# A change to a kernel

A Trainium2 kernel in Tile for eight cores. Each change is traced through the code before it is run; then its result is given, and at the end why.

## The inputs

From the reference program:

~~~python
kernel_name = 'mk_seq_postln_d1_jaxref_r4_d46044'
~~~

The reference program's inputs, by name, type and shape, before any split over the cores:

~~~text
L0_attn_x: bfloat16 [32, 512, 256]
L0_attn_Wq: bfloat16 [256, 256]
L0_attn_Wk: bfloat16 [256, 256]
L0_attn_Wv: bfloat16 [256, 256]
L0_attn_Wf1: bfloat16 [256, 32]
L0_attn_Wf2: bfloat16 [32, 256]
L0_attn_Wbeta: bfloat16 [256, 8]
L0_attn_Wog1: bfloat16 [256, 32]
L0_attn_Wog2: bfloat16 [32, 256]
L0_attn_norm_w: bfloat16 [256]
L0_attn_Wo: bfloat16 [256, 256]
L0_ffn_W: bfloat16 [256, 256]
L0_ffn_b: bfloat16 [256]
L0_ffn_lora_down: bfloat16 [4, 100]
L0_ffn_lora_up: bfloat16 [50, 4]
L0_ffn_down_aux: bfloat16 [100, 256]
L0_ffn_up_aux: bfloat16 [256, 50]
~~~

## The kernel

This version passes the check below. Lines that stand in the diff are not repeated here, as marked.

~~~python
import numpy as np
import ml_dtypes
import concourse.bass as bass
from concourse import mybir
BF = mybir.dt.bfloat16
F32 = mybir.dt.float32
OP = mybir.AluOpType
AF = mybir.ActivationFunctionType
AX = mybir.AxisListType
NSEG = 8
E_CLAMP = 8886110.5
def input_shard_spec():
    return {"L0_attn_x": (("core_a", "core_b", "hbm"), None, None)}
def _consts():
    bf = ml_dtypes.bfloat16
    ident = np.eye(128, dtype=np.float32).astype(bf)
    ones_bd = np.kron(np.eye(4, dtype=np.float32), np.ones((32, 32), np.float32)).astype(bf)
    mc = np.zeros((2, 64, 2, 8, 2, 2, 4), np.float32)
    for b in range(2):
        for cp in range(4):
            for cc in range(2):
                base = cp * 16 + cc * 8
                for ty in range(2):
                    for t in range(8):
                        e = t if ty == 1 else t - 1
                        for r in range(8):
                            if e >= 4 and 4 <= r <= e:
                                mc[b, base + r, cc, t, ty, b, cp] = -1.0
                            if e <= 3 and e < r <= 3:
                                mc[b, base + r, cc, t, ty, b, cp] = 1.0
    mc = mc.reshape(128, 256)
    am = np.zeros((4, 2, 8, 2, 2, 8), np.uint32)
    for cc in range(2):
        for t in range(8):
            am[:, cc, : t + 1, :, cc, t] = 1
    am = am.reshape(128, 16)
    cm = np.zeros((4, 2, 16, 2), np.float32)
    cm[:, 0, :, 0] = 1.0
    cm[:, 1, :, 1] = 1.0
    return ident, ones_bd, mc, am, cm.reshape(128, 2)
def _body(tc, ins, outs, exchange=True, dbg=None):
    nc = tc.nc
    x = ins["L0_attn_x"]
    out = outs[0]
    NS = mybir.DependencyInfo(mybir.DependencyClass.NoSync, mybir.DependencyReason.DATA)
    class Bank:
        def __init__(self, t):
            self.t = t
            self.first = None
        def mm(self, o, lhsT, rhs):
            i = nc.tensor.matmul(o, lhsT, rhs, start=self.first is None, stop=True, skip_group_check=True)
            if self.first is None:
                self.first = i
            else:
                tc.add_manual_dep(i.ins, self.first.ins.name, NS, reason="bank start")
            return i
    ident_np, ones_np, mc_np, am_np, cm_np = _consts()
    cm_d = nc.inline_tensor(cm_np, name="c_cm")
    ident_d = nc.inline_tensor(ident_np, name="c_ident")
    ones_d = nc.inline_tensor(ones_np, name="c_ones")
    mc_d = nc.inline_tensor(mc_np, name="c_mc")
    am_d = nc.inline_tensor(am_np, name="c_am")
    from contextlib import ExitStack
    with ExitStack() as es:
        cp_ = es.enter_context(tc.tile_pool(name="const", bufs=1))
        wk = es.enter_context(tc.tile_pool(name="work", bufs=1))
        xp = es.enter_context(tc.tile_pool(name="xin", bufs=5))
        wk2 = es.enter_context(tc.tile_pool(name="work2", bufs=2))
        sm = es.enter_context(tc.tile_pool(name="small", bufs=2))
        gp = es.enter_context(tc.tile_pool(name="pgen", bufs=4, space=bass.MemoryType.PSUM))
        sp = es.enter_context(tc.tile_pool(name="pseq", bufs=1, space=bass.MemoryType.PSUM))
        ident = cp_.tile([128, 128], BF, name="ident")
        ones_bd = cp_.tile([128, 128], BF, name="ones_bd")
        mc = cp_.tile([128, 256], F32, name="mc")
        am = cp_.tile([128, 16], mybir.dt.uint32, name="am")
        cmask = cp_.tile([128, 2], F32, name="cmask")
        xsegs = {}
        def load_x(s):
            xt = xp.tile([128, 2, 256], BF, name="xt")
            xsegs[s] = xt
            for b in range(4):
                nc.sync.dma_start(
                    out=xt[(b % 2) * 64 : (b % 2) * 64 + 64, b // 2, :], in_=x[b, s * 64 : s * 64 + 64, :]
                )
        nc.sync.dma_start(out=ident[:], in_=ident_d[:, :])
        load_x(0)
        wq = cp_.tile([128, 2, 256], BF, name="wq")
        wk_ = cp_.tile([128, 2, 256], BF, name="wk_")
        wv = cp_.tile([128, 2, 256], BF, name="wv")
        wo = cp_.tile([128, 2, 256], BF, name="wo")
        wfg = cp_.tile([128, 2, 64], BF, name="wfg")
        w2 = cp_.tile([64, 256], BF, name="w2")
        wb = cp_.tile([128, 2, 8], BF, name="wb")
        wbe = cp_.tile([128, 2, 8, 32], BF, name="wbe")
        nw = cp_.tile([128, 2], BF, name="nw")
        nc.sync.dma_start(out=wfg[:, :, 0:32], in_=ins["L0_attn_Wf1"][:, :].rearrange("(k p) n -> p k n", p=128))
        nc.sync.dma_start(out=wfg[:, :, 32:64], in_=ins["L0_attn_Wog1"][:, :].rearrange("(k p) n -> p k n", p=128))
        nc.sync.dma_start(out=w2[0:32, :], in_=ins["L0_attn_Wf2"][:, :])
        nc.sync.dma_start(out=w2[32:64, :], in_=ins["L0_attn_Wog2"][:, :])
        nc.sync.dma_start(out=mc[:], in_=mc_d[:, :])
        nc.sync.dma_start(out=wk_[:], in_=ins["L0_attn_Wk"][:, :].rearrange("(k p) n -> p k n", p=128))
        nc.sync.dma_start(out=ones_bd[:], in_=ones_d[:, :])
        nc.sync.dma_start(out=wb[:], in_=ins["L0_attn_Wbeta"][:, :].rearrange("(k p) n -> p k n", p=128))
        nc.sync.dma_start(out=wq[:], in_=ins["L0_attn_Wq"][:, :].rearrange("(k p) n -> p k n", p=128))
        nc.sync.dma_start(out=wv[:], in_=ins["L0_attn_Wv"][:, :].rearrange("(k p) n -> p k n", p=128))
        nc.sync.dma_start(out=am[:], in_=am_d[:, :])
        nc.sync.dma_start(out=cmask[:], in_=cm_d[:, :])
        nc.sync.dma_start(out=wo[:], in_=ins["L0_attn_Wo"][:, :].rearrange("(k p) n -> p k n", p=128))
        with nc.allow_non_contiguous_dma(reason="norm weights on partitions"):
            nc.sync.dma_start(out=nw[:], in_=ins["L0_attn_norm_w"][:].rearrange("(k p) -> p k", p=128))
        load_x(1)
        nc.vector.tensor_copy(wbe[:], wb[:].unsqueeze(3).broadcast_to((128, 2, 8, 32)))
        wbe_f = wbe[:].rearrange("p k h c -> p k (h c)")
        eps6 = cp_.tile([128, 1], F32, name="eps6")
        eps6k = cp_.tile([128, 1], F32, name="eps6k")
        one1 = cp_.tile([128, 1], F32, name="one1")
        nc.vector.memset(eps6[:], 1e-6)
        nc.vector.memset(eps6k[:], 4e-6)
        nc.vector.memset(one1[:], 1.0)
        def zeros(name, shape, n, eng=None):
            ts = []
            for i in range(n):
                t = cp_.tile(shape, BF, name=f"{name}{i}")
                (eng or nc.gpsimd).memset(t[:], 0.0)
                ts.append(t)
            return ts
        vx = zeros("vx", [128, 16, 2, 32], 1, nc.vector)
        tm = zeros("tm", [128, 32, 32], 1, nc.vector)
        ttm = zeros("ttm", [128, 32, 32], 1, nc.vector)
        cbd = zeros("cbd", [128, 4, 32, 32], 1, nc.vector)
        at = zeros("at", [128, 32, 16], 2)
        rsbd = zeros("rsbd", [128, 4, 32, 32], 1)
        tbd = zeros("tbd", [128, 4, 32, 32], 1, nc.vector)
        xrbd = zeros("xrbd", [128, 4, 32, 32], 1)
        ksbd = zeros("ksbd", [128, 4, 32, 32], 1, nc.vector)
        sbd = zeros("sbd", [128, 4, 32, 32], 1)
        wbd = zeros("wbd", [128, 4, 32, 32], 1)
        tbd += zeros("tbdb", [128, 4, 32, 32], 1)
        xrbd += zeros("xrbdb", [128, 4, 32, 32], 1)
        ksbd += zeros("ksbdb", [128, 4, 32, 32], 1)
        for t_ in (tm[0], ttm[0]):
            for i in range(32):
                nc.vector.memset(t_[:, i, i : i + 1], 1.0)
        wet = cp_.tile([128, 2, 256], BF, name="wet")
        wfin = cp_.tile([128, 2, 256], BF, name="wfin")
        ua = cp_.tile([128, 2, 50], BF, name="ua")
        da = cp_.tile([100, 256], BF, name="da")
        ldt = cp_.tile([100, 4], BF, name="ldt")
        lut = cp_.tile([4, 50], BF, name="lut")
        t1 = cp_.tile([4, 256], BF, name="t1")
        t2 = cp_.tile([50, 256], BF, name="t2")
        uat = cp_.tile([50, 256], BF, name="uat")
        brow = cp_.tile([1, 256], BF, name="brow")
        ones1 = cp_.tile([1, 128], BF, name="ones1")
        nwf = cp_.tile([128, 2], F32, name="nwf")
        def setup_ffn():
            nc.sync.dma_start(out=wfin[:], in_=ins["L0_ffn_W"][:, :].rearrange("(k p) n -> p k n", p=128))
            nc.sync.dma_start(out=ua[:], in_=ins["L0_ffn_up_aux"][:, :].rearrange("(k p) n -> p k n", p=128))
            nc.sync.dma_start(out=da[:], in_=ins["L0_ffn_down_aux"][:, :])
            with nc.allow_non_contiguous_dma(reason="small transposed loads"):
                nc.sync.dma_start(out=ldt[:], in_=ins["L0_ffn_lora_down"][:, :].rearrange("r d -> d r"))
                nc.sync.dma_start(out=lut[:], in_=ins["L0_ffn_lora_up"][:, :].rearrange("u r -> r u"))
            nc.sync.dma_start(out=brow[:], in_=ins["L0_ffn_b"][:].rearrange("(o n) -> o n", o=1))
            nc.vector.memset(ones1[:], 1.0)
            p1 = gp.tile([4, 256], F32, name="p1", tag="gen")
            nc.tensor.matmul(p1[:], ldt[:], da[:], start=True, stop=True)
            nc.vector.tensor_copy(t1[:], p1[:])
            p2 = gp.tile([50, 256], F32, name="p2", tag="gen")
            nc.tensor.matmul(p2[:], lut[:], t1[:], start=True, stop=True)
            nc.vector.tensor_copy(t2[:], p2[:])
            p3 = gp.tile([50, 256], BF, name="p3", tag="gen")
            for o in range(2):
                nc.tensor.transpose(p3[:, o * 128 : o * 128 + 128], ua[:, o, :], ident[:])
            nc.vector.tensor_copy(uat[:], p3[:])
            p4 = Bank(gp.tile([128, 2, 256], F32, name="p4", tag="gen"))
            for i in range(2):
                p4.mm(p4.t[:, i, :], t2[:, i * 128 : i * 128 + 128], uat[:])
                for o in range(2):
                    p4.mm(p4.t[:, i, o * 128 : o * 128 + 128], wfin[:, o, i * 128 : i * 128 + 128], ident[:])
            nc.vector.tensor_copy(wet[:], p4.t[:])
            nc.vector.tensor_scalar(nwf[:], nw[:], 0.125, None, OP.mult)
            for g in range(2):
                nc.vector.tensor_scalar(wo[:, g, :], wo[:, g, :], nwf[:, g : g + 1], None, OP.mult)
# ... lines 184 to 283 stand in the diff
            nc.gpsimd.tensor_copy(P8[:], Pt[:, 7:16:8, 1, :])
# ... lines 285 to 332 stand in the diff
                for i in range(8):
                    u = j * 8 + i
                    gbk.mm(gbk.t[:, i, :], bd(cbd[0], u), rq[:, :, u])
                nc.scalar.activation(Nt[:, :, j * 8 : j * 8 + 8].rearrange("p t u -> p u t"), gbk.t[:, :, 0:32], AF.Copy, scale=-1.0)
# ... lines 337 to 342 stand in the diff
            def blk(t, r0, c0, step, n, m):
                a = t[:, r0 : r0 + 1, c0 : c0 + 1]
                return bass.AP(a.tensor, a.offset, [list(a.ap[0]), [step * 33, n], [32, m], [1, m]])
            def blkT(t, r0, c0, step, n, m):
                a = t[:, r0 : r0 + 1, c0 : c0 + 1]
                return bass.AP(a.tensor, a.offset, [list(a.ap[0]), [step * 33, n], [1, m], [32, m]])
            def pts(t, r0, c0, step, n):
                a = t[:, r0 : r0 + 1, c0 : c0 + 1]
                return bass.AP(a.tensor, a.offset, [list(a.ap[0]), [step * 33, n]])
            nc.vector.tensor_copy(pts(T, 1, 0, 2, 16), pts(Ni, 1, 0, 2, 16))
            nc.vector.tensor_copy(pts(TT, 0, 1, 2, 16), pts(Ni, 1, 0, 2, 16))
            tmp = wk.tile([128, 1024], BF, name="tmp")
            Yt = wk.tile([128, 128], BF, name="Yt")
            for m in (2, 4, 8):
                n = 16 // m
# ... lines 358 to 364 stand in the diff
                            a[:, q].unsqueeze(2).broadcast_to((128, m, m, m)),
# ... lines 366 to 378 stand in the diff
                q = slice(32 * h, 32 * h + 32)
                nc.sync.dma_start(out=tbd[pb][q, h], in_=Tt[q])
            XRd = wk.tile([128, 32, 32], BF, name="XRd", tag="nt")
            for j in range(2):
                xb = Bank(gp.tile([128, 16, 32], F32, name="xb", tag="gen"))
                for i in range(16):
                    u = j * 16 + i
                    xb.mm(xb.t[:, i, :], bd(rsbd[0], u), Tt[:, :, u])
                us = slice(j * 16, j * 16 + 16)
                nc.scalar.activation(XRd[:, :, us].rearrange("p t u -> p u t"), xb.t[:], AF.Copy, scale=-1.0)
# ... lines 389 to 504 stand in the diff
                    (recv,) = co.sems
                    n = co.remote_dma_broadcast_einops(
# ... lines 507 to 546 stand in the diff
~~~

## The check

Each version is built for the chip and then run in the instruction-level simulator with its race detector on. The run must end, and the outputs must be finite and agree with the reference within bounds. A version can fail by a data race, a semaphore race, a deadlock, NaN or inf, wrong values, a read of memory that it has not written, or a refusal by the build. The simulator fills memory that was never written with NaN and refuses most reads of bytes that still belong to an earlier tile. Tile gives a tile its slot at its first write; tiles of one tag take their slots in the order in which the code first writes them, while other ready work may be reordered; a deadlock over slots is found when the kernel is built. The race detector takes semaphore waits and drains, with what follows from them, as order. Queue order serves between TensorE's matmuls and transposes, except in the row-tile case below; on another engine it does not order a compute instruction's write after an earlier compute instruction's read, whatever the distance. It also counts as data races, when nothing orders them, two engines on one PSUM bank and 32-partition quadrant, reads included; two matmuls from different row tiles of one tiling mode into one bank and quadrant; and two Pool instructions in which different Q7 cores both read or both write the same 16 partitions, the cores being counted from each operand's start partition. A wait on an engine's compute instruction covers its earlier compute instructions. Most reads of SBUF or PSUM bytes last written under another tensor's name are refused, padding included.

## Change 1, to the kernel above

~~~diff
--- before.py
+++ after.py
@@ -184,100 +184,97 @@
         state = {}
         def bd(t, u):
             return t[:].rearrange("p h x u -> p (h x) u")[:, :, u]
-        last_tab = [None]
-        def tab(i):
-            if last_tab[0] is not None:
-                tc.add_manual_dep(i.ins, last_tab[0].ins.name, NS, reason="table order")
-            last_tab[0] = i
-        def pre_a1(s):
+        def px_transposed(src, name):
+            px = gp.tile([128, 2, 256], BF, name=name, tag="gen")
+            for p in range(2):
+                for h in range(2):
+                    nc.tensor.transpose(px[:, h, p * 128 : p * 128 + 128], src[:, p, h * 128 : h * 128 + 128], ident[:])
+            return px
+        def proj(w, xT):
+            b = Bank(gp.tile([128, 512], F32, name="pp", tag="gen"))
+            bv = b.t[:].rearrange("p (t g n) -> p g n t", g=2, n=16)
+            for g in range(2):
+                for kh in range(2):
+                    b.mm(bv[:, g], w[:, kh, g * 128 : g * 128 + 128], xT[:, kh, :])
+            return b.t
+        def tanh_half(p, name, dt=F32, bufs=2):
+            th = wk.tile([128, 512], dt, name=name, bufs=bufs)
+            nc.scalar.activation(th[:], p[:], AF.Tanh, scale=0.5)
+            return th
+        def silu2(p, th, o, view=lambda t: t):
+            nc.vector.scalar_tensor_tensor(o, view(th[:]), 1.0, view(p[:]), OP.add, OP.mult)
+        def t16(t):
+            return t[:].rearrange("p (t u) -> p t u", t=16)
+        def both(t):
+            return t16(t).unsqueeze(2).broadcast_to((128, 16, 2, 32))
+        def pre_a(s):
             d = state.setdefault(s, {})
             if s + 2 < NSEG:
                 load_x(s + 2)
-            px = gp.tile([128, 2, 256], BF, name="px", tag="gen")
-            for p in range(2):
-                for h in range(2):
-                    nc.tensor.transpose(px[:, h, p * 128 : p * 128 + 128], xsegs[s][:, p, h * 128 : h * 128 + 128], ident[:])
+            px = px_transposed(xsegs[s], "px")
             xT = wk.tile([128, 2, 256], BF, name="xT")
             nc.scalar.copy(xT[:], px[:])
-            def proj(w):
-                b = Bank(gp.tile([128, 512], F32, name="pp", tag="gen"))
-                bv = b.t[:].rearrange("p (t g n) -> p g n t", g=2, n=16)
-                for g in range(2):
-                    for kh in range(2):
-                        b.mm(bv[:, g], w[:, kh, g * 128 : g * 128 + 128], xT[:, kh, :])
-                return b.t
+            yield
             zb = Bank(gp.tile([64, 256], F32, name="zb", tag="gen"))
             for kh in range(2):
                 zb.mm(zb.t[:], wfg[:, kh, :], xT[:, kh, :])
+            pk = proj(wk_, xT)
             zT = wk.tile([64, 256], BF, name="zT")
             nc.vector.tensor_copy(zT[:], zb.t[:])
-            def silu2(w, o, view):
-                p = proj(w)
-                th = wk.tile([128, 512], F32, name="th", bufs=2)
-                tab(nc.scalar.activation(th[:], p[:], AF.Tanh, scale=0.5))
-                nc.vector.scalar_tensor_tensor(o, view(th[:]), 1.0, view(p[:]), OP.add, OP.mult)
+            thk = tanh_half(pk, "th")
+            yield
+            pv = proj(wv, xT)
+            thv = tanh_half(pv, "th")
             k_s = wk.tile([128, 512], BF, name="k_s")
-            silu2(wk_, k_s[:], lambda t: t)
+            silu2(pk, thk, k_s[:])
             ksq = wk.tile([128, 512], BF, name="ksq", tag="sq")
             nc.gpsimd.tensor_tensor(ksq[:], k_s[:], k_s[:], OP.mult)
-            ssb = gp.tile([128, 512], F32, name="ssb", tag="gen")
-            nc.tensor.matmul(ssb[:], ones_bd[:], ksq[:], start=True, stop=True)
-            d["ssb"] = ssb
             fb = Bank(gp.tile([128, 2, 256], F32, name="fb", tag="gen"))
             for p in range(2):
                 fb.mm(fb.t[:, p, :], zT[0:32, p * 128 : p * 128 + 128], w2[0:32, :])
             ef = wk.tile([128, 512], F32, name="ef")
-            tab(nc.scalar.activation(ef[:], fb.t[:].rearrange("p a b -> p (a b)"), AF.Exp, scale=-1.0))
+            nc.scalar.activation(ef[:], fb.t[:].rearrange("p a b -> p (a b)"), AF.Exp, scale=-1.0)
+            yield
+            vxt = vx[0]
+            silu2(pv, thv, vxt[:, :, 1, :], lambda t: t.rearrange("p (t u) -> p t u", t=16))
             nc.vector.tensor_scalar(ef[:], ef[:], E_CLAMP, None, OP.min)
-            d["ef"] = ef
-            pbt = proj(wbe_f)
-            tb = wk.tile([128, 512], BF, name="tb")
-            tab(nc.scalar.activation(tb[:], pbt[:], AF.Tanh, scale=0.5))
+            pbt = proj(wbe_f, xT)
+            tb = tanh_half(pbt, "tb", BF, 1)
+            pq = proj(wq, xT)
+            thq = tanh_half(pq, "th")
             q_s = wk.tile([128, 512], BF, name="q_s")
-            silu2(wq, q_s[:], lambda t: t)
-            vxt = vx[0]
-            silu2(wv, vxt[:, :, 1, :], lambda t: t.rearrange("p (t u) -> p t u", t=16))
-            gb = Bank(gp.tile([128, 512], F32, name="gb", tag="gen"))
-            for g in range(2):
-                gb.mm(gb.t[:, g * 256 : g * 256 + 256], w2[32:64, g * 128 : g * 128 + 128], zT[32:64, :])
-            tg = wk.tile([128, 512], BF, name="tg", bufs=4)
-            tab(nc.scalar.activation(tg[:], gb.t[:], AF.Tanh, scale=0.5))
-            d["tg"] = tg
+            ssb = gp.tile([128, 512], F32, name="ssb", tag="gen")
+            nc.tensor.matmul(ssb[:], ones_bd[:], ksq[:], start=True, stop=True)
+            silu2(pq, thq, q_s[:])
+            yield
+            lf = wk.tile([128, 2, 256], F32, name="lf")
+            nc.scalar.activation(lf[:].rearrange("p a b -> p (a b)"), ef[:], AF.Ln, bias=one1[:])
+            lnk = wk.tile([128, 512], F32, name="lnk")
+            nc.scalar.activation(lnk[:], ssb[:], AF.Ln, bias=eps6k[:])
             Vs = wk.tile([128, 32, 32], BF, name="Vs", bufs=3)
             nc.vector.transpose(Vs[:], vxt[:].rearrange("p t y u -> p u (t y)"))
             d["Vs"] = Vs
-            d.update(k_s=k_s, q_s=q_s, tb=tb)
-        def logs(sa, sp_):
-            if sa is not None:
-                d = state[sa]
-                lf = wk.tile([128, 2, 256], F32, name="lf")
-                tab(nc.scalar.activation(lf[:].rearrange("p a b -> p (a b)"), d["ef"][:], AF.Ln, bias=one1[:]))
-                lnk = wk.tile([128, 512], F32, name="lnk", tag="lnk")
-                tab(nc.scalar.activation(lnk[:], d["ssb"][:], AF.Ln, bias=eps6k[:]))
-                d.update(lf=lf)
-            if sp_ is not None:
-                lny = wk.tile([128, 512], F32, name="lny", tag="lny")
-                tab(nc.scalar.activation(lny[:], state[sp_]["ssy"][:], AF.Ln, bias=eps6[:], scale=1.0 / 2048.0))
-            if sa is not None:
-                rs = wk.tile([128, 512], BF, name="rs")
-                tab(nc.scalar.activation(rs[:], lnk[:], AF.Exp, scale=-0.5))
-                d["rs"] = rs
-            if sp_ is not None:
-                rsy = wk.tile([128, 512], BF, name="rsy")
-                tab(nc.scalar.activation(rsy[:], lny[:], AF.Exp, scale=-0.5))
-                state[sp_]["rsy"] = rsy
-        def pre_a2(s):
-            d = state[s]
-            lf, rs, k_s, q_s, tb = d["lf"], d["rs"], d["k_s"], d["q_s"], d["tb"]
-            Pt = wk.tile([128, 16, 2, 32], BF, name="Pt")
-            It = wk.tile([128, 16, 2, 32], BF, name="It")
+            yield
+            rs = wk.tile([128, 512], BF, name="rs")
+            nc.scalar.activation(rs[:], lnk[:], AF.Exp, scale=-0.5)
+            cbs = []
             for g in range(2):
                 cb = Bank(gp.tile([128, 32, 16], F32, name="cb", tag="gen"))
                 for p in range(2):
                     cb.mm(cb.t[:, :, p * 8 : p * 8 + 8], lf[:, p, g * 128 : g * 128 + 128], mc[:])
+                cbs.append(cb)
+            kn = wk.tile([128, 512], BF, name="kn")
+            nc.vector.tensor_tensor(kn[:], k_s[:], rs[:], OP.mult)
+            yield
+            Pt = wk.tile([128, 16, 2, 32], BF, name="Pt")
+            It = wk.tile([128, 16, 2, 32], BF, name="It")
+            for g in range(2):
                 gs = slice(g * 16, g * 16 + 16)
-                tab(nc.scalar.activation(Pt[:, :, :, gs].rearrange("p t y u -> p (t y) u"), cb.t[:], AF.Exp))
-                tab(nc.scalar.activation(It[:, :, :, gs].rearrange("p t y u -> p (t y) u"), cb.t[:], AF.Exp, scale=-1.0))
+                nc.scalar.activation(It[:, :, :, gs].rearrange("p t y u -> p (t y) u"), cbs[g].t[:], AF.Exp, scale=-1.0)
+                nc.scalar.activation(Pt[:, :, :, gs].rearrange("p t y u -> p (t y) u"), cbs[g].t[:], AF.Exp)
+            kb = wk.tile([128, 512], BF, name="kb")
+            nc.vector.scalar_tensor_tensor(kb[:], tb[:], 1.0, kn[:], OP.add, OP.mult)
+            yield
             I0 = sm.tile([128, 2, 32], BF, name="I0")
             P8 = sm.tile([128, 2, 32], BF, name="P8")
             nc.gpsimd.tensor_copy(I0[:], It[:, 0:16:8, 0, :])
@@ -285,48 +282,47 @@
             D8 = wk2.tile([128, 2, 32], BF, name="D8", bufs=3)
             nc.gpsimd.tensor_tensor(D8[:], P8[:], I0[:], OP.mult)
             d["D8"] = D8
-            kn = wk.tile([128, 512], BF, name="kn")
-            nc.vector.tensor_tensor(kn[:], k_s[:], rs[:], OP.mult)
-            kb = wk.tile([128, 512], BF, name="kb")
-            nc.vector.scalar_tensor_tensor(kb[:], tb[:], 1.0, kn[:], OP.add, OP.mult)
-            def t16(t):
-                return t[:].rearrange("p (t u) -> p t u", t=16)
-            def both(t):
-                return t16(t).unsqueeze(2).broadcast_to((128, 16, 2, 32))
             rq = wk2.tile([128, 48, 32], BF, name="rq")
+            cc_ = wk.tile([128, 32, 32], BF, name="cc_")
+            nc.vector.tensor_tensor(cc_[:].rearrange("p (t y) u -> p t y u", y=2), both(kn), It[:], OP.mult)
             nc.vector.tensor_tensor(rq[:, 0:32, :].rearrange("p (t y) u -> p t y u", y=2), both(kb), Pt[:], OP.mult)
             nc.vector.tensor_tensor(rq[:, 32:48, :], t16(q_s), Pt[:, :, 1, :], OP.mult)
-            cc_ = wk.tile([128, 32, 32], BF, name="cc_")
-            nc.vector.tensor_tensor(cc_[:].rearrange("p (t y) u -> p t y u", y=2), both(kn), It[:], OP.mult)
+            gb = Bank(gp.tile([128, 512], F32, name="gb", tag="gen"))
+            for g in range(2):
+                gb.mm(gb.t[:, g * 256 : g * 256 + 256], w2[32:64, g * 128 : g * 128 + 128], zT[32:64, :])
+            d["tg"] = tanh_half(gb.t, "tg", BF, 4)
+            d["rq"] = rq
+            yield
+            for h in range(4):
+                nc.sync.dma_start(out=cbd[0][32 * h : 32 * h + 32, h], in_=cc_[32 * h : 32 * h + 32])
+            rq0 = wk.tile([128, 32, 32], BF, name="rq0")
             kp = wk.tile([128, 32, 32], BF, name="kp")
             qt = wk2.tile([128, 2, 8, 32], BF, name="qt", bufs=3)
-            rq0 = wk.tile([128, 32, 32], BF, name="rq0")
+            for c in range(2):
+                nc.gpsimd.tensor_tensor(
+                    rq0[:, 16 * c : 16 * c + 16], rq[:, 16 * c : 16 * c + 16], I0[:, c : c + 1].broadcast_to((128, 16, 32)), OP.mult
+                )
+            yield
+            Rs = wk2.tile([128, 32, 32], BF, name="Rs")
+            nc.vector.transpose(Rs[:].rearrange("p c u -> p u c"), rq0[:].rearrange("p t u -> p u t"))
             for c in range(2):
                 nc.gpsimd.tensor_tensor(
                     kp[:, 16 * c : 16 * c + 16], cc_[:, 16 * c : 16 * c + 16], P8[:, c : c + 1].broadcast_to((128, 16, 32)), OP.mult
                 )
+            yield
+            Ks = wk2.tile([128, 32, 32], BF, name="Ks")
+            nc.vector.transpose(Ks[:].rearrange("p c u -> p u c"), kp[:].rearrange("p t u -> p u t"))
+            for c in range(2):
                 nc.gpsimd.tensor_tensor(
                     qt[:, c], rq[:, 32 + 8 * c : 40 + 8 * c], I0[:, c : c + 1].broadcast_to((128, 8, 32)), OP.mult
                 )
-                nc.gpsimd.tensor_tensor(
-                    rq0[:, 16 * c : 16 * c + 16], rq[:, 16 * c : 16 * c + 16], I0[:, c : c + 1].broadcast_to((128, 16, 32)), OP.mult
-                )
             d["qt"] = qt
-            for h in range(4):
-                nc.sync.dma_start(out=cbd[0][32 * h : 32 * h + 32, h], in_=cc_[32 * h : 32 * h + 32])
-            Rs = wk2.tile([128, 32, 32], BF, name="Rs")
-            nc.vector.transpose(Rs[:].rearrange("p c u -> p u c"), rq0[:].rearrange("p t u -> p u t"))
-            Ks = wk2.tile([128, 32, 32], BF, name="Ks")
-            nc.vector.transpose(Ks[:].rearrange("p c u -> p u c"), kp[:].rearrange("p t u -> p u t"))
-            d.update(Rs=Rs, Ks=Ks, rq=rq)
+            d.update(Rs=Rs, Ks=Ks)
+            yield
         def pre_b(s):
             d = state[s]
             pb = s % 2
             rq = d["rq"]
-            for h in range(4):
-                q = slice(32 * h, 32 * h + 32)
-                nc.sync.dma_start(out=rsbd[0][q, h], in_=d["Rs"][q])
-                nc.sync.dma_start(out=ksbd[pb][q, h], in_=d["Ks"][q])
             Nt = wk.tile([128, 32, 32], BF, name="Nt", tag="nt")
             for j in range(4):
                 gbk = Bank(gp.tile([128, 8, 48], F32, name="gbk", tag="gen"))
@@ -337,6 +333,15 @@
                 nc.vector.copy_predicated(
                     at[pb][:, j * 8 : j * 8 + 8, :], am[:].unsqueeze(1).broadcast_to((128, 8, 16)), gbk.t[:, :, 32:48]
                 )
+                if j == 1:
+                    for h in range(4):
+                        q = slice(32 * h, 32 * h + 32)
+                        nc.sync.dma_start(out=rsbd[0][q, h], in_=d["Rs"][q])
+                    yield
+            for h in range(4):
+                q = slice(32 * h, 32 * h + 32)
+                nc.sync.dma_start(out=ksbd[pb][q, h], in_=d["Ks"][q])
+            yield
             Ni = wk.tile([128, 32, 32], BF, name="Ni")
             nc.vector.transpose(Ni[:], Nt[:])
             T, TT = tm[0], ttm[0]
@@ -358,7 +363,7 @@
                 st = 2 * m
                 t4 = tmp[:, 0 : n * m * m * m].rearrange("p (n i k j) -> p n i k j", n=n, i=m, k=m)
                 y3 = Yt[:, 0 : n * m * m].rearrange("p (n k i) -> p n k i", n=n, k=m)
-                def prod(a, b, o, oT=None):
+                def prod(a, b, o):
                     for q in range(n):
                         nc.vector.tensor_tensor(
                             t4[:, q],
@@ -366,13 +371,15 @@
                             b[:, q].unsqueeze(1).broadcast_to((128, m, m, m)),
                             OP.mult,
                         )
-                    t3 = tmp[:, 0 : n * m * m * m].rearrange("p (n i k j) -> p n (i k) j", n=n, i=m, k=m)
                     with nc.allow_low_precision(reason="fp32 sums rounded to bf16 operands"):
-                        nc.vector.tensor_reduce(o, tmp[:, 0 : n * m * m * m].rearrange("p (n i k j) -> p n i k j", n=n, i=m, k=m), AX.X, OP.add)
-                prod(blk(Ni, m, 0, st, n, m), blk(TT, 0, 0, st, n, m), y3.rearrange("p n k i -> p n i k"))
+                        nc.vector.tensor_reduce(o, t4, AX.X, OP.add)
+                prod(blk(Ni, m, 0, st, n, m), blk(TT, 0, 0, st, n, m), y3)
+                if m == 8:
+                    yield
                 prod(blk(T, m, m, st, n, m), y3, blk(T, m, 0, st, n, m))
                 if m < 8:
                     nc.vector.tensor_copy(blkT(TT, 0, m, st, n, m), blk(T, m, 0, st, n, m))
+                yield
             Tt = wk.tile([128, 32, 32], BF, name="Tt")
             nc.vector.transpose(Tt[:], T[:])
             for h in range(4):
@@ -389,116 +396,145 @@
             for h in range(4):
                 q = slice(32 * h, 32 * h + 32)
                 nc.sync.dma_start(out=xrbd[pb][q, h], in_=XRd[q])
+            yield
         def new_Sh():
             return wk2.tile([128, 32, 32], BF, name="Sh")
         cur = {"Sh": new_Sh()}
         nc.vector.memset(cur["Sh"][:, :, 0:8], 0.0)
-        def seq(s):
+        def seq_w0(s, c):
+            d = state[s]
+            wps = Bank(sp.tile([128, 256], F32, name="wps", tag="w", bufs=2))
+            for bg in range(8):
+                u = bg * 4 + c // 2
+                wps.mm(wps.t[:, bg * 32 : bg * 32 + 32], bd(tbd[s % 2], u), d["Vs"][:, u, :])
+            cur["wps"] = wps
+        def seq(s, c):
             d = state[s]
             pb = s % 2
-            oT = Bank(sp.tile([128, 8, 8, 8], F32, name="oT", tag="o", bufs=2))
-            d["oT"] = oT.t
-            for hf in range(2):
-                Sh = cur["Sh"]
-                Wh = wk2.tile([128, 32, 32], BF, name="Wh")
-                for j in range(4):
-                    c = hf * 4 + j
-                    cpi, cc = c // 2, c % 2
-                    S = Sh[:, :, j * 8 : j * 8 + 8]
-                    wps = Bank(sp.tile([128, 256], F32, name="wps", tag="w", bufs=1))
-                    for bg in range(8):
-                        u = bg * 4 + cpi
-                        wps.mm(wps.t[:, bg * 32 : bg * 32 + 32], bd(tbd[pb], u), d["Vs"][:, u, :])
-                    for bg in range(8):
-                        u = bg * 4 + cpi
-                        wps.mm(wps.t[:, bg * 32 : bg * 32 + 32], bd(xrbd[pb], u), S[:, :, bg])
-                    W = Wh[:, :, j * 8 : j * 8 + 8]
-                    nc.scalar.activation(W.rearrange("p v g -> p g v"), wps.t[:].rearrange("p (g v) -> p g v", v=32), AF.Identity, scale=cmask[:, cc : cc + 1])
-                    last = s == NSEG - 1 and c == 7
-                    if last:
-                        break
-                    tmpS = sm.tile([128, 32, 8], F32, name="tmpS")
-                    p8 = d["D8"][:, cc : cc + 1, cpi : 32 : 4]
-                    nc.gpsimd.tensor_tensor(tmpS[:], S, p8.broadcast_to((128, 32, 8)), OP.mult)
-                    sps = Bank(sp.tile([128, 256], F32, name="sps", tag="s", bufs=1))
-                    for bg in range(8):
-                        u = bg * 4 + cpi
-                        sps.mm(sps.t[:, bg * 32 : bg * 32 + 32], bd(ksbd[pb], u), W[:, :, bg])
-                    if j == 3:
-                        cur["Sh"] = new_Sh()
-                        So = cur["Sh"][:, :, 0:8]
-                    else:
-                        So = Sh[:, :, j * 8 + 8 : j * 8 + 16]
-                    nc.vector.tensor_tensor(So, sps.t[:].rearrange("p (g v) -> p v g", v=32), tmpS[:], OP.add)
+            j = c % 4
+            if c == 0:
+                seq_w0(s, c)
+                d["oT"] = Bank(sp.tile([128, 8, 8, 8], F32, name="oT", tag="o", bufs=1))
+            if j == 0:
+                cur["Wh"] = wk2.tile([128, 32, 32], BF, name="Wh")
+            Sh, Wh, wps = cur["Sh"], cur["Wh"], cur["wps"]
+            cpi, cc = c // 2, c % 2
+            S = Sh[:, :, j * 8 : j * 8 + 8]
+            for bg in range(8):
+                u = bg * 4 + cpi
+                wps.mm(wps.t[:, bg * 32 : bg * 32 + 32], bd(xrbd[pb], u), S[:, :, bg])
+            W = Wh[:, :, j * 8 : j * 8 + 8]
+            nc.scalar.activation(
+                W.rearrange("p v g -> p g v"), wps.t[:].rearrange("p (g v) -> p g v", v=32), AF.Identity, scale=cmask[:, cc : cc + 1]
+            )
+            last = s == NSEG - 1 and c == 7
+            if not last:
+                tmpS = sm.tile([128, 32, 8], F32, name="tmpS")
+                p8 = d["D8"][:, cc : cc + 1, cpi : 32 : 4]
+                nc.gpsimd.tensor_tensor(tmpS[:], S, p8.broadcast_to((128, 32, 8)), OP.mult)
+            yield
+            if not last:
+                sps = Bank(sp.tile([128, 256], F32, name="sps", tag="s", bufs=1))
+                for bg in range(8):
+                    u = bg * 4 + cpi
+                    sps.mm(sps.t[:, bg * 32 : bg * 32 + 32], bd(ksbd[pb], u), W[:, :, bg])
+                if j == 3:
+                    cur["Sh"] = new_Sh()
+                    So = cur["Sh"][:, :, 0:8]
+                else:
+                    So = Sh[:, :, j * 8 + 8 : j * 8 + 16]
+                nc.vector.tensor_tensor(So, sps.t[:].rearrange("p (g v) -> p v g", v=32), tmpS[:], OP.add)
+            if c < 7:
+                seq_w0(s, c + 1)
+            if j == 3:
                 for h in range(4):
                     q = slice(32 * h, 32 * h + 32)
                     nc.sync.dma_start(out=sbd[0][q, h], in_=Sh[q])
                     nc.sync.dma_start(out=wbd[0][q, h], in_=Wh[q])
-                for j in range(4):
-                    c = hf * 4 + j
-                    cpi, cc = c // 2, c % 2
-                    for bg in range(8):
-                        u = bg * 4 + cpi
-                        o = oT.t[:, bg, c, :]
-                        oT.mm(o, bd(sbd[0], j * 8 + bg), d["qt"][:, cc, :, u])
-                        oT.mm(o, bd(wbd[0], j * 8 + bg), at[pb][:, u, cc * 8 : cc * 8 + 8])
-        def post1(s):
+        def seq_o(s, c):
+            d = state[s]
+            pb = s % 2
+            oT = d["oT"]
+            j, cpi, cc = c % 4, c // 2, c % 2
+            for bg in range(8):
+                u = bg * 4 + cpi
+                o = oT.t[:, bg, c, :]
+                oT.mm(o, bd(sbd[0], j * 8 + bg), d["qt"][:, cc, :, u])
+                oT.mm(o, bd(wbd[0], j * 8 + bg), at[pb][:, u, cc * 8 : cc * 8 + 8])
+        def lstat(ps, name):
+            st = sm.tile([128, 2, 6], F32, name=f"st{name}")
+            mv = sm.tile([128, 2, 2], F32, name=f"mv{name}")
+            for p in range(2):
+                nc.vector.bn_stats(st[:, p, :], ps[:, p, :])
+                nc.vector.bn_aggr(mv[:, p, :], st[:, p, :])
+            return mv
+        def lrstd(mv, name):
+            vv = sm.tile([128, 2], F32, name=f"vv{name}")
+            rstd = sm.tile([128, 2], F32, name=f"rstd{name}")
+            nb = sm.tile([128, 2], F32, name=f"nb{name}")
+            tn = sm.tile([128, 2], F32, name=f"tn{name}")
+            ti = sm.tile([128, 2], mybir.dt.int32, name=f"ti{name}")
+            e = nc.gpsimd
+            e.tensor_scalar(vv[:], mv[:, :, 1], 1e-5, None, OP.add)
+            e.tensor_scalar(ti[:], vv[:].bitcast(mybir.dt.int32), 1, None, OP.arith_shift_right)
+            e.tensor_scalar(rstd[:].bitcast(mybir.dt.int32), ti[:], -1, 0x5F3759DF, OP.mult, OP.add)
+            for _ in range(3):
+                e.tensor_tensor(tn[:], rstd[:], rstd[:], OP.mult)
+                e.tensor_tensor(tn[:], tn[:], vv[:], OP.mult)
+                e.tensor_scalar(tn[:], tn[:], -0.5, 1.5, OP.mult, OP.add)
+                e.tensor_tensor(rstd[:], rstd[:], tn[:], OP.mult)
+            e.tensor_tensor(nb[:], mv[:, :, 0], rstd[:], OP.mult)
+            e.tensor_scalar(nb[:], nb[:], -1.0, None, OP.mult)
+            return rstd, nb
+        def lapply(ps, o, rstd, nb):
+            for p in range(2):
+                nc.scalar.activation(o[:, p, :], ps[:, p, :], AF.Identity, bias=nb[:, p : p + 1], scale=rstd[:, p : p + 1])
+        def post(s):
             d = state[s]
             y0 = wk2.tile([128, 512], BF, name="y0")
             nc.vector.scalar_tensor_tensor(
-                y0[:], d["tg"][:], 1.0, d["oT"][:].rearrange("p g c t -> p (g c t)"), OP.add, OP.mult
+                y0[:], d["tg"][:], 1.0, d["oT"].t[:].rearrange("p g c t -> p (g c t)"), OP.add, OP.mult
             )
             ysq = wk.tile([128, 512], BF, name="ysq", tag="sq")
             nc.gpsimd.tensor_tensor(ysq[:], y0[:], y0[:], OP.mult)
+            yield
             ssy = gp.tile([128, 512], F32, name="ssy", tag="gen")
             nc.tensor.matmul(ssy[:], ones_bd[:], ysq[:], start=True, stop=True)
-            d.update(y0=y0, ssy=ssy)
-        def post2(s):
-            d = state[s]
-            y0, rsy = d["y0"], d["rsy"]
+            lny = wk.tile([128, 512], F32, name="lny")
+            nc.scalar.activation(lny[:], ssy[:], AF.Ln, bias=eps6[:], scale=1.0 / 2048.0)
+            yield
+            rsy = wk.tile([128, 512], BF, name="rsy")
+            nc.scalar.activation(rsy[:], lny[:], AF.Exp, scale=-0.5)
             yn = wk.tile([128, 512], BF, name="yn")
             nc.vector.tensor_tensor(yn[:], y0[:], rsy[:], OP.mult)
-            def lnorm(ps, o, name):
-                st = sm.tile([128, 2, 6], F32, name=f"st{name}")
-                mv = sm.tile([128, 2, 2], F32, name=f"mv{name}")
-                for p in range(2):
-                    nc.vector.bn_stats(st[:, p, :], ps[:, p, :])
-                    nc.vector.bn_aggr(mv[:, p, :], st[:, p, :])
-                vv = sm.tile([128, 2], F32, name=f"vv{name}")
-                rstd = sm.tile([128, 2], F32, name=f"rstd{name}")
-                tn = sm.tile([128, 2], F32, name=f"tn{name}")
-                ti = sm.tile([128, 2], mybir.dt.int32, name=f"ti{name}")
-                nc.vector.tensor_scalar(vv[:], mv[:, :, 1], 1e-5, None, OP.add)
-                nc.vector.tensor_scalar(ti[:], vv[:].bitcast(mybir.dt.int32), 1, None, OP.arith_shift_right)
-                nc.vector.tensor_scalar(rstd[:].bitcast(mybir.dt.int32), ti[:], -1, 0x5F3759DF, OP.mult, OP.add)
-                for _ in range(3):
-                    nc.vector.tensor_tensor(tn[:], rstd[:], rstd[:], OP.mult)
-                    nc.vector.tensor_tensor(tn[:], tn[:], vv[:], OP.mult)
-                    nc.vector.tensor_scalar(tn[:], tn[:], -0.5, 1.5, OP.mult, OP.add)
-                    nc.vector.tensor_tensor(rstd[:], rstd[:], tn[:], OP.mult)
-                for p in range(2):
-                    nc.vector.tensor_scalar(o[:, p, :], ps[:, p, :], mv[:, p, 0:1], rstd[:, p : p + 1], OP.subtract, OP.mult)
+            yield
             ab = Bank(gp.tile([128, 2, 256], F32, name="ab", tag="gen"))
             for p in range(2):
                 ab.mm(ab.t[:, p, :], ident[:], xsegs[s][:, p, :])
                 for g in range(2):
                     ab.mm(ab.t[:, p, :], yn[:, g * 256 + p * 128 : g * 256 + p * 128 + 128], wo[:, g, :])
+            mv = lstat(ab.t, "a")
+            rstd, nb = lrstd(mv, "a")
+            yield
             x1 = wk2.tile([128, 2, 256], BF, name="x1")
-            lnorm(ab.t, x1, "a")
-            px = gp.tile([128, 2, 256], BF, name="px1", tag="gen")
-            for p in range(2):
-                for h in range(2):
-                    nc.tensor.transpose(px[:, h, p * 128 : p * 128 + 128], x1[:, p, h * 128 : h * 128 + 128], ident[:])
+            lapply(ab.t, x1, rstd, nb)
+            yield
+            px = px_transposed(x1, "px1")
             x1T = wk.tile([128, 2, 256], BF, name="x1T")
             nc.scalar.copy(x1T[:], px[:])
+            yield
             fb = Bank(gp.tile([128, 2, 256], F32, name="ffb", tag="gen"))
             for p in range(2):
                 fb.mm(fb.t[:, p, :], ident[:], x1[:, p, :])
                 fb.mm(fb.t[:, p, :], ones1[:], brow[:])
                 for h in range(2):
                     fb.mm(fb.t[:, p, :], x1T[:, h, p * 128 : p * 128 + 128], wet[:, h, :])
+            mv = lstat(fb.t, "b")
+            rstd, nb = lrstd(mv, "b")
+            yield
             x2 = wk2.tile([128, 2, 256], BF, name="x2")
-            lnorm(fb.t, x2, "b")
+            lapply(fb.t, x2, rstd, nb)
+            yield
             if exchange:
                 every = wk.tile([128, 8, 512], BF, name="every")
                 with tc.collective(replica_groups=[list(range(8))], shared_outs=[every[:]], sems=1) as co:
@@ -507,40 +543,50 @@
                         every[:], x2[:].rearrange("p a b -> p (a b)"), remote_sem=recv, repeat="R p f -> S p R f"
                     )
                     co.wait_inc(recv, 16, acquire=[every[:]])
+                d["every"] = every
+            else:
+                for b in range(4):
+                    nc.sync.dma_start(
+                        out=out[b, s * 64 : s * 64 + 64, :], in_=x2[(b % 2) * 64 : (b % 2) * 64 + 64, b // 2, :]
+                    )
+            yield
+            if exchange:
                 for b in range(2):
                     for p in range(2):
                         nc.sync.dma_start(
                             out=out[2 * p + b : 32 : 4, s * 64 : s * 64 + 64, :].rearrange("r t d -> t r d"),
                             in_=every[b * 64 : b * 64 + 64, :, p * 256 : p * 256 + 256],
                         )
-            else:
-                for b in range(4):
-                    nc.sync.dma_start(
-                        out=out[b, s * 64 : s * 64 + 64, :], in_=x2[(b % 2) * 64 : (b % 2) * 64 + 64, b // 2, :]
-                    )
-        pre_a1(0)
-        logs(0, None)
-        pre_a2(0)
-        pre_b(0)
-        pre_a1(1)
-        logs(1, None)
-        pre_a2(1)
+            yield
+        A_AT = [-3, -2, -1, 0, 1, 2, 3, 4, 5, 6, 7]
+        B_AT = [0, 1, 2, 3, 4, 5, 6]
+        P_AT = [1, 2, 2, 3, 5, 6, 7, 9, 10, 14]
+        O_AT = [4, 4, 5, 5, 8, 8, 9, 9]
+        plan = {}
+        for s in range(NSEG):
+            for stage, at_, base, grp in ((post(s), P_AT, 8 * s + 8, 0), (pre_a(s), A_AT, 8 * s - 16, 1), (pre_b(s), B_AT, 8 * s - 8, 2)):
+                for o in at_:
+                    plan.setdefault(base + o, []).append((grp, s, stage))
+            for c, o in enumerate(O_AT):
+                plan.setdefault(8 * s + o, []).append((-1, s, c))
         setup_ffn()
-        for s in range(NSEG + 1):
-            if s < NSEG:
-                seq(s)
-            if s + 1 < NSEG:
-                pre_b(s + 1)
-            a = s + 2 if s + 2 < NSEG else None
-            p = s - 1 if s >= 1 else None
-            if a is not None:
-                pre_a1(a)
-            if p is not None:
-                post1(p)
-            logs(a, p)
-            if a is not None:
-                pre_a2(a)
-            if p is not None:
-                post2(p)
+        def filler(items):
+            for grp, s, it in items:
+                if grp == -1:
+                    seq_o(s, it)
+                else:
+                    next(it)
+        E = mybir.EngineType
+        with tc.manual_schedule(engines={E.PE, E.Activation, E.DVE, E.Pool, E.SP}):
+            for t in range(min(plan), max(plan) + 1):
+                items = sorted(plan.get(t, []), key=lambda i: i[0])
+                if 0 <= t < 8 * NSEG:
+                    g = seq(t // 8, t % 8)
+                    next(g)
+                    filler([i for i in items if i[0] <= 0])
+                    next(g, None)
+                    filler([i for i in items if i[0] > 0])
+                else:
+                    filler(items)
 def kernel(tc, ins, outs):
     _body(tc, ins, outs)
~~~

### Trace

1. The diff, hunk by hunk.
 - `pre_a1`, `logs` and `pre_a2` become one generator `pre_a` with helpers; the `tab` dependencies go. It touches tag `gen` (4 PSUM banks), `xt` through `load_x(s + 2)`, `vx[0]`, `cbd[0]`, and work tiles.
 - `pre_b` becomes a generator; the `rsbd` and `ksbd` DMAs move to after `j == 1` and after the `j` loop.
 - `prod` loses `oT` and reduces `t4` directly; `y3` replaces its rearranged view.
 - `seq` splits into `seq_w0`, `seq`, `seq_o`; `wps` goes to 2 bufs, `oT` to 1.
 - `lnorm` becomes `lstat`, `lrstd` (Pool) and `lapply` (ScalarE); `post` is a generator around the exchange.
 - The driver becomes a table of slots under `tc.manual_schedule(engines={E.PE, E.Activation, E.DVE, E.Pool, E.SP})`.

2. Do the generators have as many yields as table entries? `pre_a` yields after xT, thk, ef, q_s, Vs, kn, kb, rq, rq0, kp and the last update: 11, and `A_AT` has 11. `pre_b`: two in the gbk part, one for m=2, one for m=4, two for m=8, one at the end: 7, as in `B_AT`. `post` yields 10 times, as in `P_AT`. `seq` yields once and its second call is `next(g, None)`. No StopIteration arises.

3. PSUM banks: gen 4, w 2, s 1, o 1 make 8 of 2 KiB, which fits. Is `gen` ever over four live? Slots mod 8: at 6, `pk` is held while two `xb` come, so 3. At 7, `ffb`, `pk`, `pv` are 3, then `pk` goes before `fb`. At 0, `ffb` and `pv` are held; `pv` is read out before `pbt`, `pq`, `ssb`; then `ffb`, `ssb` and two `gbk` make 4. At 2 and 3, two `cb` and `ab` make 3. Slots come from a free pool, so four suffice in written order.

4. `oT` with one buffer: `oT(s)` is last read by y0 at 8s+9, after `seq_o` of group -1 in that slot; `oT(s+1)` is first written at 8s+12. The early tile() call in `seq` at 8s+8 takes no slot. This one holds.

5. Two- and three-buffer tiles: `Vs` is written at 8s-15 and last read by `seq_w0(s, 7)` at 8s+6, a span under 24 for three buffers. `qt` spans 8s-10 to 8s+9, also under 24. `tg` spans 8s-12 to 8s+9, with four buffers. `Sh` is replaced in the second half of c=3 or 7, and the old one is released by the DMAs just after. All fit.

6. `xt` is in a pool with `bufs=5`, a line the diff does not touch. Who holds the slots? `load_x(0)` and `load_x(1)` run up front. `pre_a(s)` starts at 8s-16-3 = 8s-19 and calls `load_x(s + 2)`: t=-19 loads 2, t=-11 loads 3, t=-3 loads 4, t=5 loads 5. The last read of `xsegs[s]` is `ab.mm(ab.t[:, p, :], ident[:], xsegs[s][:, p, :])`, the fourth `post` stage, at 8s+8+3. For s=0 that is t=11, for s=1 t=19.
 At t=5 the tiles 0, 1, 2, 3, 4 are all still to be read, so all five slots are taken. The write of tile 5 is the sixth.

7. Can that write merely be late? The old driver also had six tiles overlapping in written order: in its iteration s=1, `pre_a1(3)` loads 5 before `post2(0)` reads 0. There the scheduler was free to issue other ready DMAs ahead of the load. Now SP is named in `manual_schedule`, and the builder's own text is not shown; the name and the engine set say that the written order is kept on SP. Under that order the DMAs after t=5 on SP include the `tbd` and `xrbd` writes of `pre_b(1)` at t=6, and the `sbd[0]` and `wbd[0]` writes in the second half of `seq(0, 7)` at t=7.
 `seq_o(0, 4)` at t=8 reads that second `sbd[0]`, as do c=5 to 7. The y0 of `post(0)` at t=9 reads the whole `oT`. Then ysq, ssy, rsy, yn lead to `ab` at t=11, which releases `xt` 0.
 The circle is closed: load 5 waits for `ab` of segment 0; `ab` waits for y0; y0 waits for the `sbd` DMA; the `sbd` DMA stands behind load 5 on SP. No other tile can give a slot, since 1 to 4 are read later still. PE's fixed order adds nothing that would break it.

8. `at[pb]`: two buffers by parity. `pre_b(s+2)` starts at 8(s+2)-8 = 8s+8 and in its first stage copies j=0,1, which is u 0 to 15, into `at[pb]`. `seq_o(s, 6)` and `seq_o(s, 7)` run at 8s+9 and read `at[pb][:, u, ...]` with u = bg*4+3: u = 3, 7, 11, 15 are already overwritten by segment s+2. For s=0 that is t=8 against t=9. Tile orders accesses as traced, so there is no race, but the values belong to another segment. Wrong output would follow if the build got that far.

9. `sbd[0]` and `wbd[0]` have one copy: the c=3 DMAs at 8s+3 precede `seq_o` c=0..3 at 8s+4 and 8s+5; the c=7 DMAs at 8s+7 precede c=4..7 at 8s+8 and 8s+9; the next write is at 8s+11. `cbd[0]` is written at slot 8s-11 and read by `pre_b(s)` at 8s-8 and 8s-7, before the write at 8s-3. These hold.

10. `lrstd` on Pool reads only SBUF tiles `mv`, `vv`, `ti`, `tn`, `rstd`, `nb`, so the no-PSUM rule for GpSimd is kept. `lapply` on ScalarE reads PSUM with [P,1] bias and scale and writes SBUF. The integer magic constant with mult and add was used in the same arithmetic on VectorE; the Trainium skill says VectorE computes integers in fp32, while it gives exact integers on GpSimd only for a 32-bit add; a rounded seed would still be mended by three Newton steps.

11. `y3` is laid out "n k i" while the first product yields (n, i, k): previously its output view was permuted so that y3[n,k,i] held sum for (i,k). Now y3[n,a,b] receives index i=a, k=b, so Y itself is stored rather than its transpose. The consumer `prod(blk(T...), y3, ...)` broadcasts `b[:, q].unsqueeze(1)`, whose rows index k and columns j; whether this is the intended form depends on the operand order, and Y = N·T with `b` as the transposed T needs b[k,j] = Y[j,k]. With m=2, `blk(TT)` is T transposed, so the second product now appears to use Y untransposed, a further source of wrong values.

12. Weighing: the slot cycle of steps 6 and 7 is found when the kernel is built, before any value exists, and comes on every order that keeps SP as written. The stale `at` and the `y3` layout would only show in a run. The forecast is a deadlock over the `xt` slots at `load_x(5)`; wrong values are the second expectation should SP's order be looser.

Verdict before the run: it deadlocks (chance of passing: 5 in 100).

### Result

The version was refused by the build.

~~~text
AssertionError: tensor_scalar on nc.gpsimd: op0=arith_shift_right and op1=bypass must each be one of bypass, add, subtract, mult, max, min, is_equal, is_gt, is_ge, is_le, is_lt, the Pool engine's TENSOR_SCALAR op set (neuron-cc: NCC_IXCG966 "Instruction engine check failed (Pool)"; a bit-vector op pair is a Vector-engine-only form there, NCC_IBIR766). not_equal and the bit-vector ops run on nc.vector.tensor_scalar; divide, pow, mod and abs_max on neither engine's tensor_scalar
~~~

## Trying a fix

The message refuses op0=arith_shift_right with op1=bypass on nc.gpsimd: the Pool set has no shift. In `lrstd` the change set `e = nc.gpsimd`, so the line that fills `ti` went there; `lnorm` had it on VectorE. The build stops at that line. Every other op of `lrstd` is mult or add. The shift must run on VectorE; only that line moves. Three faults of the change stand behind it. `load_x(5)` at t=5 needs a sixth `xt`, as steps 6 and 7 found. `seq_o(s, 6)` and `seq_o(s, 7)` at 8s+9 read `at[pb]` after `pre_b(s + 2)` wrote it at 8s+8 (step 8); slot 8 runs them first. `y3` now holds Y[i,k], while the second product needs b[k,j] = Y[j,k] (step 11).

~~~diff
--- before.py
+++ after.py
@@ -65,5 +65,5 @@
         cp_ = es.enter_context(tc.tile_pool(name="const", bufs=1))
         wk = es.enter_context(tc.tile_pool(name="work", bufs=1))
-        xp = es.enter_context(tc.tile_pool(name="xin", bufs=5))
+        xp = es.enter_context(tc.tile_pool(name="xin", bufs=6))
         wk2 = es.enter_context(tc.tile_pool(name="work2", bufs=2))
         sm = es.enter_context(tc.tile_pool(name="small", bufs=2))
@@ -374,5 +374,5 @@
                     with nc.allow_low_precision(reason="fp32 sums rounded to bf16 operands"):
                         nc.vector.tensor_reduce(o, t4, AX.X, OP.add)
-                prod(blk(Ni, m, 0, st, n, m), blk(TT, 0, 0, st, n, m), y3)
+                prod(blk(Ni, m, 0, st, n, m), blk(TT, 0, 0, st, n, m), y3.rearrange("p n k i -> p n i k"))
                 if m == 8:
                     yield
@@ -477,5 +477,5 @@
             e = nc.gpsimd
             e.tensor_scalar(vv[:], mv[:, :, 1], 1e-5, None, OP.add)
-            e.tensor_scalar(ti[:], vv[:].bitcast(mybir.dt.int32), 1, None, OP.arith_shift_right)
+            nc.vector.tensor_scalar(ti[:], vv[:].bitcast(mybir.dt.int32), 1, None, OP.arith_shift_right)
             e.tensor_scalar(rstd[:].bitcast(mybir.dt.int32), ti[:], -1, 0x5F3759DF, OP.mult, OP.add)
             for _ in range(3):
@@ -562,5 +562,5 @@
         B_AT = [0, 1, 2, 3, 4, 5, 6]
         P_AT = [1, 2, 2, 3, 5, 6, 7, 9, 10, 14]
-        O_AT = [4, 4, 5, 5, 8, 8, 9, 9]
+        O_AT = [4, 4, 5, 5, 8, 8, 8, 8]
         plan = {}
         for s in range(NSEG):
~~~

The shift has a legal engine, and Tile orders `vv` to `ti` to `rstd` across it. Six `xt` slots cover tiles 0 to 5 at t=5 and 1 to 6 at t=13, for 1 KiB more per partition. The `sbd` DMAs at 8s+7 precede slot 8, and y0 still reads at 8s+9. Remaining risks are SBUF space, the integer mult and add on Pool, and the collective under the manual schedule; they weigh less than the closed faults. Chance of passing: 72 in 100.

The patched version was refused by the build.

~~~text
ValueError: add_manual_dep: a NoSync edge I-313 (traced at kernel.py:51) -> I-312 (traced at kernel.py:51) (reason: bank start) is not allowed inside a manual_schedule() region
~~~

### A second try, on top of the first

The run shows that the first fault is gone: no Pool refusal is left, and one that it hid now shows. `Bank.mm` keeps its first matmul and, for each later one, calls `tc.add_manual_dep` with the NoSync class, reason "bank start". The message refuses that edge from I-313 to I-312 inside `manual_schedule()`. The `p4` bank of `setup_ffn` is traced before the region and may have such edges; the next bank traced is `zb` in the second stage of `pre_a(0)`, at t=-18, whose second `zb.mm` asks for the edge. The change put the driver into the region and left `mm` as it was. A repair must keep the start=True matmul first without an edge there. The region names `E.PE`, so written order does it. The edge stays for banks traced outside, by one flag in `Bank`, which covers every caller.

~~~diff
--- before.py
+++ after.py
@@ -45,4 +45,5 @@
     NS = mybir.DependencyInfo(mybir.DependencyClass.NoSync, mybir.DependencyReason.DATA)
     class Bank:
+        in_order = False
         def __init__(self, t):
             self.t = t
@@ -52,5 +53,5 @@
             if self.first is None:
                 self.first = i
-            else:
+            elif not Bank.in_order:
                 tc.add_manual_dep(i.ins, self.first.ins.name, NS, reason="bank start")
             return i
@@ -578,4 +579,5 @@
                     next(it)
         E = mybir.EngineType
+        Bank.in_order = True
         with tc.manual_schedule(engines={E.PE, E.Activation, E.DVE, E.Pool, E.SP}):
             for t in range(min(plan), max(plan) + 1):
~~~

No bank inside the region asks for an edge any more, and each bank's start=True matmul is traced before its others, an order that PE keeps. `p4` is traced before the flag is set and keeps its edges. Counted over the slots, `gen` never needs more than four banks and `xt` six slots. What is left is the collective inside the region and the integer steps on Pool, which holds the odds down. Chance of passing: 73 in 100.

The patched version passed the check.

The run confirms that the build takes the patched version and its outputs agree with the reference; it was not run on a chip. The patch cures both build faults. That PE keeps the written order inside the region is inferred from the engine set that the code names, since the text of `manual_schedule` is not printed; the right values of the run agree with it. It gives up the Pool place of one shift, one `xt` slot's space, and slot 9 for `seq_o` of c=6 and 7. The hunks for `xt`, `O_AT` and `y3` were not run alone, so that each was needed is not proven. "`seq_o(s, 6)` and `seq_o(s, 7)` at 8s+9" met the overwrite for s up to 5, where `pre_b(s + 2)` exists.

## Why change 1 failed

Which operations Pool's `tensor_scalar` accepts is a matter of the engine, apart from where its operands lie; that list comes from the first message. Before the change `lnorm` held the shift on `nc.vector`, where the message says bit-vector operations run. The second rule comes from the second message: no manual NoSync edge between two instructions of this kernel's region, which names PE, Activation, DVE, Pool and SP. Before the change there was no region, so the bank edges were legal. That check comes late: `zb` is traced at t=-18, long before the shift at t=11, yet the shift was refused first.

On a chip. The build refuses this version, so no program exists and nothing reaches a chip.

The trace in hindsight. Step 10 went wrong. It checked that `lrstd` reads only SBUF and discussed "The integer magic constant with mult and add", but passed over the line between, `OP.arith_shift_right` with `e = nc.gpsimd`. Setting the removed `nc.vector` lines beside the new `e` lines shows the engine change operation by operation. Step 1 named the region, and no step asked whether `tc.add_manual_dep` in `Bank.mm`, a line that the diff does not touch, may be called there.

Step 12 ranked the slot cycle first. Scheduling happens on leaving the Tile context, while the Pool assertion stops an instruction being built, so the cycle was never tested. Steps 6 and 7 count the slots correctly, but no run showed the deadlock, and the patched version has a sixth `xt` slot.

Step 5 has a slip without consequence: `qt` is first written in the last stage of `pre_a`, at 8s-9 and not 8s-10, and the span stays under 24. Step 8's overwrite was not run either; the patched version reads `at` at 8s+8, before the overwrite in that slot. Step 11 hedged what follows from the printed `prod`: without the rearrange, `y3` holds the product itself, where the second `prod` needs it transposed. The patched version restores the rearrange.

To carry over. When a change moves `tensor_scalar` arithmetic from VectorE to Pool, check each operation against the set the message lists, and not only the operands' memory; a shift is not in it. When it puts code into a `manual_schedule` region, check the untouched helpers that the code calls for manual NoSync edges.
